# A change to a kernel

A Trainium2 kernel in Tile for eight cores. Each change is traced through the code before it is run; then its result is given, and at the end why.

## The inputs

From the reference program:

~~~python
kernel_name = 'mk_decoder_preln_d1_seqx_r8_658dee'
~~~

The reference program's inputs, by name, type and shape, before any split over the cores:

~~~text
x: bfloat16 [2, 512, 128]
ctx_768: bfloat16 [2, 32, 96]
L0_attn_W_attn: bfloat16 [128, 384]
L0_attn_b_attn: bfloat16 [384]
L0_attn_W_proj: bfloat16 [128, 128]
L0_attn_b_proj: bfloat16 [128]
L0_xattn_Wq: bfloat16 [128, 1024]
L0_xattn_Wk: bfloat16 [96, 1024]
L0_xattn_Wv: bfloat16 [96, 1024]
L0_xattn_Wo: bfloat16 [1024, 128]
L0_xattn_bo: bfloat16 [128]
L0_ffn_router_w: bfloat16 [8, 128]
L0_ffn_gate_w: bfloat16 [8, 352, 128]
L0_ffn_up_w: bfloat16 [8, 352, 128]
L0_ffn_down_w: bfloat16 [8, 128, 352]
~~~

## The kernel

This version passes the check below.

~~~python
import math
from contextlib import ExitStack
from concourse import mybir
import concourse.bass as bass
F32 = mybir.dt.float32
F32R = mybir.dt.float32r
F16 = mybir.dt.float16
BF = mybir.dt.bfloat16
U32 = mybir.dt.uint32
I32 = mybir.dt.int32
ACT = mybir.ActivationFunctionType
ALU = mybir.AluOpType
AX = mybir.AxisListType
EPS = 1e-5
RS8 = 8.0 ** -0.5
SAFE = 75.0
def input_shard_spec():
    eight = ("core_a", "core_b", "hbm")
    four = ("core_b", "hbm")
    return {
        "x": ("core_a", None, None),
        "ctx_768": ("core_a", None, None),
        "L0_xattn_Wq": (None, four),
        "L0_xattn_Wk": (None, four),
        "L0_xattn_Wv": (None, four),
        "L0_xattn_Wo": (four, None),
        "L0_ffn_gate_w": (eight, None, None),
        "L0_ffn_up_w": (eight, None, None),
        "L0_ffn_down_w": (eight, None, None),
    }
def kernel(tc, ins, outs):
    nc = tc.nc
    E = mybir.EngineType
    with tc.sbuf_pool(name="sb", bufs=1) as sb, tc.psum_pool(name="psM", bufs=3) as psM, \
            tc.psum_pool(name="psW", bufs=1) as psW:
        with tc.manual_schedule(engines={E.PE, E.DVE, E.Activation, E.Pool, E.SP}):
            body(tc, nc, ins, outs[0], sb, psM, psW)
def body(tc, nc, ins, out, sb, psM, psW):
    V, S, G, T = nc.vector, nc.scalar, nc.gpsimd, nc.tensor
    E = mybir.EngineType
    D = nc.sync
    x = ins["x"][0]
    groups = [list(range(8))]
    def t(name, shape, dt):
        return sb.tile(shape, dt, name=name)
    def pm(shape, dt, name):
        return psM.tile(shape, dt, name=name, tag="m")
    wqkv = t("wqkv", [128, 384], BF)
    D.dma_start(out=wqkv[:], in_=ins["L0_attn_W_attn"][:, :])
    S.preload_act_table_set("natural_log_exp_and_others")
    pid_a = S.partition_id()
    pid_v = V.partition_id()
    xo4 = t("xo4", [128, 4, 128], BF)
    D.dma_start(out=xo4[:], in_=x.rearrange("(p j) d -> p j d", j=4))
    xo = t("xo", [128, 1, 128], BF)
    xk = t("xk", [128, 4, 128], BF)
    D.dma_start(out=xk[:, 0:2, :], in_=x[0:256, :].rearrange("(k p) d -> p k d", k=2))
    D.dma_start(out=xk[:, 2:4, :], in_=x[256:512, :].rearrange("(k p) d -> p k d", k=2))
    brow = t("brow", [1, 640], BF)
    D.dma_start(out=brow[:, 0:384], in_=ins["L0_attn_b_attn"][None, :])
    ctx = t("ctx", [32, 96], BF)
    D.dma_start(out=ctx[:], in_=ins["ctx_768"][0])
    rw = t("rw", [8, 128], BF)
    D.dma_start(out=rw[:], in_=ins["L0_ffn_router_w"][:, :])
    cwq = t("cwq", [128, 256], BF)
    D.dma_start(out=cwq[:], in_=ins["L0_xattn_Wq"][:, :])
    cwk = t("cwk", [96, 256], BF)
    D.dma_start(out=cwk[:], in_=ins["L0_xattn_Wk"][:, :])
    cwv = t("cwv", [96, 256], BF)
    D.dma_start(out=cwv[:], in_=ins["L0_xattn_Wv"][:, :])
    cwo = t("cwo", [128, 2, 128], BF)
    D.dma_start(out=cwo[:], in_=ins["L0_xattn_Wo"].rearrange("(c p) f -> p c f", c=2))
    gn = t("gn", [88, 4, 128], BF)
    un = t("un", [88, 4, 128], BF)
    dn = t("dn", [128, 352], BF)
    D.dma_start(out=gn[:], in_=ins["L0_ffn_gate_w"][0].rearrange("(c p) h -> p c h", c=4))
    D.dma_start(out=un[:], in_=ins["L0_ffn_up_w"][0].rearrange("(c p) h -> p c h", c=4))
    D.dma_start(out=dn[:], in_=ins["L0_ffn_down_w"][0])
    wp = t("wp", [128, 128], BF)
    D.dma_start(out=wp[:], in_=ins["L0_attn_W_proj"][:, :])
    D.dma_start(out=brow[:, 384:512], in_=ins["L0_attn_b_proj"][None, :])
    D.dma_start(out=brow[:, 512:640], in_=ins["L0_xattn_bo"][None, :])
    bq, bv, bp, bo = brow[:, 0:128], brow[:, 256:384], brow[:, 384:512], brow[:, 512:640]
    idf = t("idf", [128, 128], F32)
    G.memset(idf[:], 0.0)
    G.affine_select(out=idf[:], in_=idf[:], compare_op=ALU.not_equal, fill=1.0, base=0,
                    pattern=[[-1, 128]], channel_multiplier=1)
    zb = t("zb", [128, 512], BF)
    G.memset(zb[:], 0.0)
    m3 = t("m3", [128, 4, 4], F32)
    G.memset(m3[:], 1.0)
    G.affine_select(out=m3[:], in_=m3[:], compare_op=ALU.is_ge, fill=0.0, base=0,
                    pattern=[[-8, 4], [-32, 4]], channel_multiplier=1)
    G.affine_select(out=m3[:], in_=m3[:], compare_op=ALU.is_ge, fill=0.0, base=7,
                    pattern=[[8, 4], [32, 4]], channel_multiplier=-1)
    mall = t("mall", [128, 4, 32], BF)
    G.memset(mall[:], 1.0)
    G.affine_select(out=mall[:], in_=mall[:], compare_op=ALU.is_ge, fill=0.0, base=0,
                    pattern=[[1, 4], [4, 32]], channel_multiplier=-1)
    blk = t("blk", [128, 16], BF)
    G.tensor_copy(blk[:], m3[:].rearrange("p a b -> p (a b)"))
    onesc = t("onesc", [128, 1], BF)
    G.memset(onesc[:], 1.0)
    iot = t("iot", [128, 8], F32)
    G.iota(iot[:], pattern=[[1, 8]], base=0, channel_multiplier=0, allow_small_or_imprecise_dtypes=True)
    kvd = t("kvd", [128, 4, 64], F16)
    G.memset(kvd[:], 0.0)
    wt = t("wt", [128, 736], BF)
    G.memset(wt[:, 704:736], 0.0)
    wd = t("wd", [128, 384], BF)
    G.memset(wd[96:128, 256:384], 0.0)
    pid_g = G.partition_id()
    mj = t("mj", [128, 1, 32], BF)
    G.tensor_copy(mj[:], mall[:, bass.ds(pid_g % 4, 1), :])
    cst = t("cst", [128, 2], F32)
    V.memset(cst[:, 0:1], EPS)
    V.memset(cst[:, 1:2], math.log(RS8))
    eps, lrs = cst[:, 0:1], cst[:, 1:2]
    onesr = t("onesr", [1, 128], BF)
    V.memset(onesr[:], 1.0)
    idb = t("idb", [128, 128], BF)
    idh = t("idh", [128, 128], F16)
    idr = t("idr", [128, 128], F32R)
    cm = t("cm", [128, 128], BF)
    V.tensor_copy(idb[:], idf[:])
    V.tensor_scalar(out=cm[:], in0=idf[:], scalar1=-1.0 / 128, scalar2=None, op0=ALU.add)
    P = [t(f"P{kb}", [128, 16, 128], BF) for kb in range(4)]
    V.memset(P[1][:, :, 0:32], 0.0)
    msk = t("msk", [128, 4], F32)
    V.tensor_reduce(out=msk[:], in_=m3[:], op=ALU.add, axis=AX.X)
    V.tensor_copy(idr[:], idf[:])
    V.tensor_copy(idh[:], idf[:])
    vh = t("vh", [128, 4, 16, 9], F16)
    V.memset(vh[:, :, :, 8:9], 1.0)
    G.memset(P[2][:, :, 0:64], 0.0)
    G.memset(P[3][:, :, 0:96], 0.0)
    wb = psW.tile([128, 512], F32, name="wb", tag="wb")
    def warm(n, w=512, o=0, dt=BF):
        z = zb[:].bitcast(dt)
        for _ in range(n):
            T.matmul(wb[:, o:o + w], lhsT=z[:, 0:128], rhs=z[:, 0:w], start=True, stop=True)
    st = t("st", [128, 5, 6], F32)
    mv = t("mv", [128, 5, 2], F32)
    lnv = t("lnv", [128, 5], F32)
    rsq = t("rsq", [128, 1], F32)
    rk8 = t("rk8", [128, 4], F32)
    rk = t("rk", [128, 4], F32)
    xT = t("xT", [128, 512], F32R)
    xoT = t("xoT", [128, 128], F32R)
    wc = t("wc", [128, 384], F32R)
    kT = t("kT", [128, 512], F32R)
    qr = t("qr", [128, 128], F32R)
    qz = t("qz", [128, 4, 128], F32R)
    pw0 = pm([128, 256], F32, "pw0")
    pw1 = pm([128, 128], F32, "pw1")
    pxo = pm([128, 128], BF, "pxo")
    with tc.psum_pool(name="psE", bufs=4) as psE:
        def pe(shape, dt, name):
            return psE.tile(shape, dt, name=name, tag="e")
        warm(3)
        T.matmul(pw1[:], lhsT=cm[:], rhs=wqkv[:, 0:128], start=True, stop=True)
        T.matmul(pw0[:], lhsT=cm[:], rhs=wqkv[:, 128:384], start=True, stop=True)
        S.copy(xo[:], xo4[:, bass.ds(pid_a % 4, 1), :])
        V.bn_stats(st[:, 4, :], xo4[:, bass.ds(pid_v % 4, 1), :].rearrange("p a d -> p (a d)"))
        V.tensor_copy(wc[:, 0:128], pw1[:])
        V.bn_aggr(mv[:, 4, :], st[:, 4, :])
        V.tensor_copy(wc[:, 128:256], pw0[:, 0:128])
        pxt = [pe([128, 2, 128], BF, f"pxt{a}") for a in range(2)]
        warm(3, 128)
        T.transpose(pxo[:], xo[:, 0, :], idb[:])
        for a in range(2):
            for b in range(2):
                T.transpose(pxt[a][:, b, :], xk[:, 2 * a + b, :], idb[:])
        S.copy(xoT[:], pxo[:])
        S.activation(out=lnv[:, 4:5], in_=mv[:, 4, 1:2], func=ACT.Ln, bias=eps)
        S.activation(out=rsq[:], in_=lnv[:, 4:5], func=ACT.Exp, scale=-0.5)
        S.copy(xT[:, 0:256], pxt[0][:].rearrange("p a b -> p (a b)"))
        S.copy(xT[:, 256:512], pxt[1][:].rearrange("p a b -> p (a b)"))
        for kb in range(4):
            V.bn_stats(st[:, kb, :], xk[:, kb, :])
        V.tensor_copy(wc[:, 256:384], pw0[:, 128:256])
        pk = [pe([128, 256], F32, f"pk{a}") for a in range(2)]
        pqr = pm([128, 128], F32, "pqr")
        pq = [pe([128, 1, 128], F32, f"pq{i}") for i in range(2)]
        warm(2, 128)
        T.matmul(pqr[:], lhsT=xoT[:], rhs=wc[:, 0:128], start=True, stop=True)
        for i in range(2):
            T.matmul(pq[i][:, 0, :], lhsT=bq, rhs=onesr[:], start=True, stop=False)
        T.matmul(pk[0][:], lhsT=wc[:, 128:256], rhs=xT[:, 0:256], start=True, stop=True)
        V.tensor_scalar(out=qr[:], in0=pqr[:], scalar1=rsq[:], scalar2=None, op0=ALU.mult)
        for kb in range(4):
            V.bn_aggr(mv[:, kb, :], st[:, kb, :])
        S.copy(kT[:, 0:256], pk[0][:])
        for i in range(2):
            T.matmul(pq[i][:, 0, :], lhsT=qr[:], rhs=idr[:], start=False, stop=True)
        T.matmul(pk[1][:], lhsT=wc[:, 128:256], rhs=xT[:, 256:512], start=True, stop=True)
        warm(2)
        S.activation(out=qz[:, 3, :], in_=pq[1][:, 0, :], func=ACT.Copy, scale=msk[:, 3:4])
        V.tensor_tensor(out=qz[:, 0:3, :], in0=pq[0][:].to_broadcast([128, 3, 128]),
                        in1=msk[:, 0:3].rearrange("p (c o) -> p c o", o=1).to_broadcast([128, 3, 128]), op=ALU.mult)
        V.tensor_copy(kT[:, 256:512], pk[1][:])
        S.activation(out=lnv[:, 0:4], in_=mv[:, 0:4, 1], func=ACT.Ln, bias=eps)
        S.activation(out=rk8[:], in_=lnv[:, 0:4], func=ACT.Exp, scale=-0.5, bias=lrs)
        S.activation(out=rk[:], in_=lnv[:, 0:4], func=ACT.Exp, scale=-0.5)
    ctT = t("ctT", [96, 32], BF)
    cqt = t("cqt", [128, 2, 128], F16)
    rwt = t("rwt", [128, 8], BF)
    rc = t("rc", [128, 8], F32)
    bT = t("bT", [128, 128], F32)
    abA = t("abA", [128, 128], F16)
    abB = t("abB", [128, 144], F16)
    bvc = t("bvc", [128, 1], F32)
    boc = t("boc", [128, 1], F32)
    abaA = t("abaA", [128, 8, 128], F16)
    abaB = t("abaB", [128, 8, 144], F16)
    aoA = t("aoA", [128, 4, 128], F16)
    aoB = t("aoB", [128, 4, 144], F16)
    wta = t("wta", [128, 8, 736], BF)
    wda = t("wda", [128, 8, 384], BF)
    every = t("every", [128, 8, 128], BF)
    def acc(o, lhsT, rhs, start=False):
        T.matmul(o, lhsT=lhsT, rhs=rhs, start=start, stop=False, skip_group_check=True)
    def base(rows, cols):
        acc(rows[:], onesr[:], bp, True)
        acc(cols[:], bp, onesr[:], True)
        acc(rows[:], idb[:], xo[:, 0, :])
        acc(cols[:], xo[:, 0, :], idb[:])
    def scores(kb, a):
        nq = 128 - 32 * kb
        ss = psS.tile([128, 2, 512], F32, name=f"ss{kb}{a}", tag="S")
        for r in range(2):
            rr = slice(64 * a + 32 * r, 64 * a + 32 * r + 32)
            T.matmul(ss[:, r, 0:4 * nq], lhsT=kT[rr, 128 * kb:128 * kb + 128], rhs=qz[rr, :, 32 * kb:128],
                     start=True, stop=True)
        S.activation(out=P[kb][:, 8 * a:8 * a + 8, 32 * kb:128].rearrange("p (r c) q -> p r c q", r=2),
                     in_=ss[:, :, 0:4 * nq].rearrange("p r (c q) -> p r c q", c=4), func=ACT.Exp,
                     scale=rk8[:, kb:kb + 1])
    def diag(kb, a, eng):
        dg = P[kb][:, 8 * a:8 * a + 8, 32 * kb:32 * kb + 32]
        eng.tensor_tensor(out=dg, in0=dg, in1=mj[:].to_broadcast([128, 8, 32]), op=ALU.mult)
    def av(kb, a, first, last):
        for h in range(8 * a, 8 * a + 8):
            T.matmul(pav[:, h, :], lhsT=P[kb][:, h, :], rhs=vh[:, kb, h, :],
                     start=first and h == 0, stop=last, skip_group_check=True)
    stack = ExitStack()
    cc = stack.enter_context(tc.collective(replica_groups=groups, shared_outs=[abaA[:], wta[:], abaB[:], wda[:], every[:]], sems=5))
    sA, sG, sB, sD, sE = cc.sems
    seq = [(kb, a) for kb in (1, 0, 2, 3) for a in range(2)]
    with tc.psum_pool(name="psS", bufs=2, reuse_waits="tile") as psS:
        scores(*seq[0])
        diag(*seq[0], G)
        scores(*seq[1])
        diag(*seq[1], G)
        pct = pm([128, 40], BF, "pct")
        T.transpose(pct[0:96, 0:32], ctx[:], idb[0:32, 0:32])
        T.transpose(pct[:, 32:40], rw[:], idb[0:8, 0:8])
        V.tensor_copy(ctT[:], pct[0:96, 0:32])
        V.tensor_copy(rwt[:], pct[:, 32:40])
        pv = pm([128, 4, 16, 8], F32, "pv")
        for kb in range(4):
            T.matmul(pv[:, kb].rearrange("p h d -> p (h d)"), lhsT=xT[:, 128 * kb:128 * kb + 128],
                     rhs=wc[:, 256:384], start=True, stop=True)
        V.tensor_tensor(out=vh[:, :, :, 0:8], in0=pv[:],
                        in1=rk[:].rearrange("p (k a b) -> p k a b", a=1, b=1).to_broadcast([128, 4, 16, 8]),
                        op=ALU.mult)
        pqt = pm([128, 2, 128], F32, "pqt")
        for c in range(2):
            T.matmul(pqt[:, c, :], lhsT=cwq[:, 128 * c:128 * c + 128], rhs=cm[:], start=True, stop=True)
        V.tensor_copy(cqt[:], pqt[:])
        warm(1)
        scores(*seq[2])
        diag(*seq[2], G)
        pkv = pm([128, 4, 32], F32, "pkv")
        for c in range(2):
            T.matmul(pkv[:, c, :], lhsT=cwk[:, 128 * c:128 * c + 128], rhs=ctT[:], start=True, stop=True)
            T.matmul(pkv[:, 2 + c, :], lhsT=cwv[:, 128 * c:128 * c + 128], rhs=ctT[:], start=True, stop=True)
        V.tensor_copy(kvd[0:64, :, 0:32], pkv[0:64, :, :])
        V.tensor_copy(kvd[64:128, :, 32:64], pkv[64:128, :, :])
        pgu = pm([128, 704], BF, "pgu")
        for c in range(4):
            T.transpose(pgu[:, 88 * c:88 * c + 88], gn[:, c, :], idb[0:88, 0:88])
        for c in range(4):
            T.transpose(pgu[:, 352 + 88 * c:440 + 88 * c], un[:, c, :], idb[0:88, 0:88])
        V.tensor_copy(wt[:, 0:704], pgu[:])
        scores(*seq[3])
        diag(*seq[3], G)
        pav = pm([128, 16, 9], F32, "pav")
        av(*seq[0], True, False)
        k2 = t("k2", [128, 512], BF)
        q2 = t("q2", [128, 4, 128], BF)
        kf, qf = kT[:].bitcast(F32), qz[:].bitcast(F32)
        pab = pm([128, 3, 128], F32, "pab")
        for c in range(2):
            T.matmul(pab[:, 2, 64 * c:64 * c + 64], lhsT=cwo[:, c, :], rhs=kvd[:, 2 + c, :], start=True, stop=True)
        for c in range(2):
            T.matmul(pab[:, 0, 64 * c:64 * c + 64], lhsT=cqt[:, c, :], rhs=kvd[:, c, :], start=True, stop=True)
        for c in range(2):
            T.matmul(pab[64 * c:64 * c + 64, 1, :], lhsT=kvd[:, 2 + c, :], rhs=cwo[:, c, :], start=True, stop=True)
        av(*seq[1], False, False)
        scores(*seq[4])
        V.tensor_copy(bT[:], pab[:, 2, :])
        V.tensor_scalar(out=abA[:], in0=pab[:, 0, :], scalar1=0.125, scalar2=None, op0=ALU.mult)
        V.tensor_copy(abB[:, 0:128], pab[:, 1, :])
        pwd = psW.tile([128, 512], F32, name="pwd", tag="wb")
        pcol, pbr = pwd[:, 16:26], pwd[:, 0:8]
        pdn = pwd[:, 64:256].bitcast(BF).rearrange("p (a b) -> p a b", a=3)
        T.matmul(pcol[:, 0:8], lhsT=cm[:], rhs=rwt[:], start=True, stop=True)
        T.matmul(pcol[:, 8:9], lhsT=bv, rhs=onesr[:, 0:1], start=True, stop=True)
        T.matmul(pcol[:, 9:10], lhsT=bo, rhs=onesr[:, 0:1], start=True, stop=True)
        V.tensor_copy(rc[:], pcol[:, 0:8])
        V.tensor_copy(bvc[:], pcol[:, 8:9])
        V.tensor_copy(boc[:], pcol[:, 9:10])
        cc.remote_dma_broadcast_einops(abaA[:], abA[:], remote_sem=sA, repeat="R p f -> S p R f")
        cc.remote_dma_broadcast_einops(wta[:], wt[:], remote_sem=sG, repeat="R p f -> S p R f")
        scores(*seq[5])
        diag(*seq[4], V)
        av(*seq[2], False, False)
        scores(*seq[6])
        px = pm([128, 128], F32, "px")
        pxT = pm([128, 128], F32, "pxT")
        base(px, pxT)
        scores(*seq[7])
        diag(*seq[5], V)
        av(*seq[3], False, False)
        av(*seq[4], False, False)
        av(*seq[5], False, False)
        diag(*seq[6], V)
        diag(*seq[7], V)
        S.activation(out=k2[:], in_=kf, func=ACT.Square)
        S.activation(out=q2[:], in_=qf, func=ACT.Square)
        av(*seq[6], False, True)
        av(*seq[7], False, True)
        T.matmul(pbr, lhsT=bT[:], rhs=rc[:], start=True, stop=True)
        for c, n in ((0, 128), (1, 128), (2, 96)):
            T.transpose(pdn[0:n, c, :], dn[:, 128 * c:128 * c + n], idb[:])
        rl = t("rl", [128, 16, 1], F32)
        V.reciprocal(rl[:], pav[:, :, 8:9])
        af = t("af", [128, 16, 8], F16)
        V.tensor_tensor(out=af[:], in0=pav[:, :, 0:8], in1=rl[:].to_broadcast([128, 16, 8]), op=ALU.mult)
        V.tensor_copy(abB[:, 128:136], pbr)
        V.tensor_tensor(out=abB[:, 136:144], in0=pbr, in1=abB[:, 128:136], op=ALU.subtract)
        V.tensor_copy(wd[:, 0:256], pdn[:, 0:2, :].rearrange("p a b -> p (a b)"))
        V.tensor_copy(wd[0:96, 256:384], pdn[0:96, 2, :])
        wb = psW.tile([128, 512], F32, name="wb2", tag="wb")
    with tc.psum_pool(name="psT", bufs=4, reuse_waits="tile") as psT:
        cc.wait_inc(sA, 16, acquire=[abaA[:]])
        own = bass.ds((pid_g // 4) * 4, 4)
        G.tensor_copy(aoA[:], abaA[:, own, :])
        cc.remote_dma_broadcast_einops(abaB[:], abB[:], remote_sem=sB, repeat="R p f -> S p R f")
        cc.remote_dma_broadcast_einops(wda[:], wd[:], remote_sem=sD, repeat="R p f -> S p R f")
        cc.wait_inc(sB, 16, acquire=[abaB[:]])
        G.tensor_copy(aoB[:], abaB[:, own, :])
        cc.wait_inc(sG, 16, acquire=[wta[:]])
        cc.wait_inc(sD, 16, acquire=[wda[:]])
        a2 = t("a2", [128, 4, 128], BF)
        S.activation(out=a2[:], in_=aoA[:], func=ACT.Square)
        def pT(shape, dt, name):
            return psT.tile(shape, dt, name=name, tag="t")
        pat = pT([128, 128], F16, "pat")
        T.transpose(pat[:], af[:].rearrange("p h d -> p (h d)"), idh[:])
        aT = t("aT", [128, 128], F16)
        S.activation(out=aT[:], in_=pat[:], func=ACT.Identity, bias=bvc[:])
        acc(px[:], aT[:], wp[:])
        acc(pxT[:], wp[:], aT[:])
        for kb in range(4):
            T.matmul(wb[:, 16 * kb:16 * kb + 16], lhsT=k2[:, 128 * kb:128 * kb + 128], rhs=blk[:], start=True, stop=True)
        for c in range(4):
            T.matmul(wb[:, 64:80], lhsT=q2[:, c, :], rhs=blk[:], start=c == 0, stop=c == 3)
        warm(1, 256, 128)
        def stats(n, src=px):
            s6 = t(f"s6{n}", [128, 6], F32)
            m2 = t(f"m2{n}", [128, 2], F32)
            V.bn_stats(s6[:], src[:])
            V.bn_aggr(m2[:], s6[:])
            return m2
        def rstd(n, m2):
            l = t(f"l{n}", [128, 1], F32)
            r = t(f"r{n}", [128, 1], F32)
            S.activation(out=l[:], in_=m2[:, 1:2], func=ACT.Ln, bias=eps)
            S.activation(out=r[:], in_=l[:], func=ACT.Exp, scale=-0.5)
            return r
        x1t = t("x1t", [128, 128], F16)
        S.copy(x1t[:], pxT[:])
        rs2 = rstd(2, stats(2))
        psc = [pT([128, 256], F32, f"psc{a}") for a in range(2)]
        for a in range(2):
            T.matmul(psc[a][:], lhsT=x1t[:], rhs=aoA[:, 2 * a:2 * a + 2, :], start=True, stop=True)
        x1f = t("x1f", [128, 128], F32)
        V.tensor_scalar(out=x1f[:], in0=pxT[:], scalar1=boc[:], scalar2=None, op0=ALU.add)
        plg = pm([128, 8], F32, "plg")
        acc(plg[:], x1f[:], rc[:], True)
        acc(px[:], onesr[:], bo)
        acc(pxT[:], bo, onesr[:])
        warm(3, 384, 128)
        cp = t("cp", [128, 16, 32], F32)
        cs = t("cs", [128, 16, 1], F32)
        cr = t("cr", [128, 16, 1], F32)
        cpn = t("cpn", [128, 16, 32], F16)
        hv = [slice(0, 8), slice(8, 16)]
        for a in range(2):
            S.activation(out=cp[:, hv[a], :], in_=psc[a][:].rearrange("p (h k) -> p h k", k=32), func=ACT.Exp,
                         scale=rs2[:])
        for a in range(2):
            V.tensor_reduce(out=cs[:, hv[a], :], in_=cp[:, hv[a], :], op=ALU.add, axis=AX.X)
        for a in range(2):
            V.reciprocal(cr[:, hv[a], :], cs[:, hv[a], :])
        for lo, hi in ((0, 8), (8, 12), (12, 16)):
            V.tensor_tensor(out=cpn[:, lo:hi, :], in0=cp[:, lo:hi, :], in1=cr[:, lo:hi, :].to_broadcast([128, hi - lo, 32]),
                            op=ALU.mult)
        for c in range(4):
            T.matmul(wb[:, 80 + c:81 + c], lhsT=a2[:, c, :], rhs=onesc[:], start=True, stop=True)
        gk = t("gk", [128, 4], F32)
        gcol = t("gcol", [128, 3], BF)
        g1 = t("g1", [1, 4], F32)
        g3 = t("g3", [3, 1], BF)
        seen = t("seen", [128, 2], F32)
        okf = t("okf", [1, 1], I32)
        V.tensor_reduce(out=gk[:], in_=wb[:, 0:64].rearrange("p (k h) -> p k h", h=16), op=ALU.max, axis=AX.X)
        V.tensor_reduce(out=gcol[:, 1:2], in_=wb[:, 64:80], op=ALU.max, axis=AX.X)
        V.tensor_reduce(out=gcol[:, 2:3], in_=wb[:, 80:84], op=ALU.max, axis=AX.X)
        G.tensor_tensor(out=gk[:], in0=gk[:], in1=rk8[:], op=ALU.mult)
        G.tensor_tensor(out=gk[:], in0=gk[:], in1=rk8[:], op=ALU.mult)
        pt = t("pt", [128, 4, 128], F16)
        for c in range(4):
            ppt = pT([128, 128], F16, f"ppt{c}")
            T.transpose(ppt[:], cpn[:, 4 * c:4 * c + 4, :].rearrange("p h k -> p (h k)"), idh[:])
            if c == 2:
                V.tensor_copy(pt[:, c, :], ppt[:])
            else:
                S.copy(pt[:, c, :], ppt[:])
        def logit(c):
            acc(plg[:], pt[:, c, :], aoB[:, c, 128:136])
            acc(plg[:], pt[:, c, :], aoB[:, c, 136:144])
        logit(0)
        for c in range(4):
            acc(px[:], pt[:, c, :], aoB[:, c, 0:128])
        for c in range(1, 4):
            logit(c)
        for c in range(4):
            acc(pxT[:], aoB[:, c, 0:128], pt[:, c, :])
        V.tensor_reduce(out=gcol[:, 0:1], in_=gk[:], op=ALU.max, axis=AX.X)
        mx8 = t("mx8", [128, 8], F32)
        ix8 = t("ix8", [128, 8], U32)
        ixf = t("ixf", [128, 1], F32)
        mnr = t("mnr", [128, 1], F16)
        emr = t("emr", [128, 8], F16)
        r3 = t("r3", [128, 1], F16)
        l3 = t("l3", [128, 1], F32)
        x3 = t("x3", [128, 1, 128], F16)
        x3c = t("x3c", [128, 128], F16)
        s63 = t("s63", [128, 6], F32)
        m3s = t("m3s", [128, 2], F32)
        V.bn_stats(s63[:], px[:])
        V.max(mx8[:], plg[:])
        V.bn_aggr(m3s[:], s63[:])
        V.max_index(ix8[:], mx8[:], plg[:])
        V.tensor_scalar(out=mnr[:], in0=m3s[:, 0:1], scalar1=-1.0, scalar2=None, op0=ALU.mult)
        V.tensor_copy(ixf[:], ix8[:, 0:1])
        S.activation(out=l3[:], in_=m3s[:, 1:2], func=ACT.Ln, bias=eps)
        S.activation(out=r3[:], in_=l3[:], func=ACT.Exp, scale=-0.5)
        S.preload_act_table(ACT.Silu)
        gT = pT([3, 2, 128], F32, "gT")
        T.matmul(gT[:], lhsT=gcol[:], rhs=idb[:].rearrange("p (a b) -> p a b", a=1).to_broadcast([128, 2, 128]), start=True,
                 stop=True)
        acc(pxT[:], mnr[:].to_broadcast([128, 128]), idh[:])
        warm(2, 128, 128, dt=F16)
        V.tensor_scalar(out=emr[:], in0=iot[:], scalar1=ixf[:], scalar2=None, op0=ALU.is_equal)
        V.tensor_reduce(out=g3[:], in_=gT[:, 0, :], op=ALU.max, axis=AX.X)
        psr = pm([128, 128], F32, "psr")
        T.matmul(psr[:], lhsT=r3[:].to_broadcast([128, 128]), rhs=idh[:], start=True, stop=True)
        V.tensor_copy(x3c[:], pxT[:])
        xe = t("xe", [128, 8, 128], F16)
        mk = t("mk", [128, 8, 128], BF)
        pmk = [pT([128, 2, 128], F32, f"pmk{i}") for i in range(4)]
        for i in range(4):
            for e in range(2):
                T.matmul(pmk[i][:, e, :], lhsT=emr[:, 2 * i + e:2 * i + e + 1].to_broadcast([128, 128]), rhs=idh[:],
                         start=True, stop=True)
        T.matmul(wb[0:1, 256:259], lhsT=g3[:], rhs=idb[0:3, 0:3], start=True, stop=True)
        V.tensor_copy(seen[:, 0:1], x3c[:, 0:1])
        V.tensor_tensor(out=x3[:, 0, :], in0=psr[:], in1=x3c[:], op=ALU.mult)
        V.tensor_copy(seen[:, 1:2], pmk[0][:, 1, 0:1])
        S.copy(mk[:, 6:8, :], pmk[3][:])
        for i in range(4):
            V.tensor_tensor(out=xe[:, 2 * i:2 * i + 2, :], in0=pmk[i][:] if i < 3 else mk[:, 6:8, :],
                            in1=x3[:].to_broadcast([128, 2, 128]), op=ALU.mult)
            if i < 3:
                S.copy(mk[:, 2 * i:2 * i + 2, :], pmk[i][:])
        V.tensor_copy(g1[:, 0:3], wb[0:1, 256:259])
        pg = [(pT if c else pm)([128, 128], F32, f"pg{c}") for c in range(3)]
        pu = [(pT if c else pm)([128, 128], F32, f"pu{c}") for c in range(3)]
        hs = t("hs", [128, 3, 128], F32)
        hh = t("hh", [128, 3, 128], BF)
        hhe = t("hhe", [128, 3, 8, 128], BF)
        def only(c, eng, lo, hi):
            eng.tensor_tensor(out=hhe[:, c, lo:hi, :], in0=mk[:, lo:hi, :],
                              in1=hh[:, c:c + 1, :].to_broadcast([128, hi - lo, 128]), op=ALU.mult)
        def mm(p, k, c, es):
            for e in es:
                T.matmul(p[c][:], lhsT=wta[:, e, k + 128 * c:k + 128 * c + 128], rhs=xe[:, e, :], start=e == 0,
                         stop=e == 7)
        def hid(c):
            V.tensor_tensor(out=hh[:, c, :], in0=pu[c][:], in1=hs[:, c, :], op=ALU.mult)
        for i in range(0, 8, 2):
            mm(pg, 0, 0, (i, i + 1))
            mm(pu, 352, 0, (i, i + 1))
        S.activation(out=hs[:, 0, :], in_=pg[0][:], func=ACT.Silu)
        for c in (1, 2):
            mm(pg, 0, c, range(8))
            S.activation(out=hs[:, c, :], in_=pg[c][:], func=ACT.Silu)
            mm(pu, 352, c, range(8))
        hid(0)
        only(0, G, 5, 8)
        V.tensor_tensor(out=g1[:, 3:4], in0=g1[:, 0:1], in1=g1[:, 1:2], op=ALU.mult)
        only(0, V, 0, 5)
        hid(1)
        only(1, G, 5, 8)
        V.scalar_tensor_tensor(out=g1[:, 3:4], in0=g1[:, 2:3], scalar=128.0, in1=g1[:, 3:4], op0=ALU.mult, op1=ALU.max)
        only(1, V, 0, 5)
        hid(2)
        only(2, G, 7, 8)
        V.tensor_scalar(out=okf[:], in0=g1[:, 3:4], scalar1=SAFE * SAFE, scalar2=None, op0=ALU.is_le)
        only(2, V, 0, 2)
        only(2, V, 2, 5)
        only(2, V, 5, 7)
        for c in range(3):
            for e in (range(8) if c < 2 else (0, 1, 2, 3, 4, 7, 5, 6)):
                T.matmul(px[:], lhsT=hhe[:, c, e, :], rhs=wda[:, e, 128 * c:128 * c + 128], start=False,
                         stop=(c == 2 and e == 6), skip_group_check=True)
        mine = t("mine", [128, 128], BF)
        V.tensor_copy(mine[:], px[:])
        def exact():
            S.preload_act_table_set("natural_log_exp_and_others")
            prk = pT([128, 4, 128], F32, "prk")
            for kb in range(4):
                T.matmul(prk[:, kb, :], lhsT=rk8[:, kb:kb + 1].to_broadcast([128, 128]), rhs=idf[:], start=True, stop=True)
            kn = t("kn", [128, 512], F32R)
            V.tensor_tensor(out=kn[:], in0=prk[:].rearrange("p a b -> p (a b)"), in1=kf, op=ALU.mult)
            kio = t("kio", [128, 512], F32)
            jt = t("jt", [128, 4], F32)
            jc = t("jc", [128, 1], F32)
            G.iota(kio[:], pattern=[[1, 512]], base=0, channel_multiplier=-4, allow_small_or_imprecise_dtypes=True)
            G.iota(jt[:], pattern=[[1, 4]], base=0, channel_multiplier=0, allow_small_or_imprecise_dtypes=True)
            G.tensor_copy(jc[:], jt[:, bass.ds(pid_g % 4, 1)])
            V.tensor_scalar(out=kio[:], in0=kio[:], scalar1=jc[:], scalar2=-1e10, op0=ALU.is_gt, op1=ALU.mult)
            sm = t("sm", [128, 512], F32)
            em = t("em", [128, 8], F32)
            ym = t("ym", [128, 8, 128], BF)
            emb = em[:].rearrange("p (e o) -> p e o", o=1)
            mx = t("mx", [128, 16], F32)
            pe_ = t("pe_", [128, 4, 128], F16)
            peT = t("peT", [128, 4, 128], F16)
            pa2 = pm([128, 16, 9], F32, "pa2")
            for h in range(16):
                r, c = h // 4, h % 4
                sx = pT([128, 512], F32, f"sx{h}")
                T.matmul(sx[:], lhsT=qz[32 * r:32 * r + 32, c, :], rhs=kn[32 * r:32 * r + 32, :], start=True, stop=True)
                V.tensor_tensor(out=sm[:], in0=sx[:], in1=kio[:], op=ALU.add)
                V.tensor_reduce(out=mx[:, h:h + 1], in_=sm[:], op=ALU.max, axis=AX.X)
                V.tensor_scalar(out=mx[:, h:h + 1], in0=mx[:, h:h + 1], scalar1=-1.0, scalar2=None, op0=ALU.mult)
                S.activation(out=pe_[:].rearrange("p a b -> p (a b)"), in_=sm[:], func=ACT.Exp, bias=mx[:, h:h + 1])
                pp = pT([128, 4, 128], F16, f"pp{h}")
                for kb in range(4):
                    T.transpose(pp[:, kb, :], pe_[:, kb, :], idh[:])
                V.tensor_copy(peT[:], pp[:])
                for kb in range(4):
                    T.matmul(pa2[:, h, :], lhsT=peT[:, kb, :], rhs=vh[:, kb, h, :], start=kb == 0 and h == 0,
                             stop=kb == 3, skip_group_check=True)
            V.reciprocal(rl[:], pa2[:, :, 8:9])
            V.tensor_tensor(out=af[:], in0=pa2[:, :, 0:8], in1=rl[:].to_broadcast([128, 16, 8]), op=ALU.mult)
            pat2 = pT([128, 128], F16, "pat2")
            T.transpose(pat2[:], af[:].rearrange("p h d -> p (h d)"), idh[:])
            S.activation(out=aT[:], in_=pat2[:], func=ACT.Identity, bias=bvc[:])
            qx = pm([128, 128], F32, "qx")
            qxT = pm([128, 128], F32, "qxT")
            base(qx, qxT)
            acc(qx[:], aT[:], wp[:])
            acc(qxT[:], wp[:], aT[:])
            S.copy(x1t[:], qxT[:])
            r2 = rstd("r2", stats("r2", qx))
            sx = pT([128, 512], F32, "sxc")
            T.matmul(sx[:], lhsT=x1t[:], rhs=aoA[:], start=True, stop=True)
            V.tensor_scalar(out=sm[:], in0=sx[:], scalar1=r2[:], scalar2=None, op0=ALU.mult)
            s16 = sm[:].rearrange("p (h k) -> p h k", k=32)
            m16 = mx[:].rearrange("p (h o) -> p h o", o=1)
            V.tensor_reduce(out=m16, in_=s16, op=ALU.max, axis=AX.X)
            V.tensor_tensor(out=s16, in0=s16, in1=m16.to_broadcast([128, 16, 32]), op=ALU.subtract)
            S.activation(out=cp[:], in_=s16, func=ACT.Exp)
            V.tensor_reduce(out=cs[:], in_=cp[:], op=ALU.add, axis=AX.X)
            V.reciprocal(cr[:], cs[:])
            V.tensor_tensor(out=cpn[:], in0=cp[:], in1=cr[:].to_broadcast([128, 16, 32]), op=ALU.mult)
            pp = pT([128, 4, 128], F16, "ppc")
            for c in range(4):
                T.transpose(pp[:, c, :], cpn[:, 4 * c:4 * c + 4, :].rearrange("p h k -> p (h k)"), idh[:])
            V.tensor_copy(pt[:], pp[:])
            V.tensor_scalar(out=x1f[:], in0=qxT[:], scalar1=boc[:], scalar2=None, op0=ALU.add)
            acc(qx[:], onesr[:], bo)
            acc(qxT[:], bo, onesr[:])
            lg2 = pm([128, 8], F32, "lg2")
            acc(lg2[:], x1f[:], rc[:], True)
            for c in range(4):
                acc(lg2[:], pt[:, c, :], aoB[:, c, 128:136])
                acc(lg2[:], pt[:, c, :], aoB[:, c, 136:144])
                acc(qx[:], pt[:, c, :], aoB[:, c, 0:128])
                acc(qxT[:], aoB[:, c, 0:128], pt[:, c, :])
            V.max(mx8[:], lg2[:])
            V.max_index(ix8[:], mx8[:], lg2[:])
            V.tensor_copy(ixf[:], ix8[:, 0:1])
            m3x = stats("r3x", qx)
            r3x = rstd("r3x", m3x)
            V.tensor_scalar(out=mnr[:], in0=m3x[:, 0:1], scalar1=-1.0, scalar2=None, op0=ALU.mult)
            acc(qxT[:], mnr[:].to_broadcast([128, 128]), idh[:])
            S.copy(x3[:, 0, :], qxT[:])
            V.tensor_scalar(out=emr[:], in0=iot[:], scalar1=ixf[:], scalar2=r3x[:], op0=ALU.is_equal, op1=ALU.mult)
            V.tensor_scalar(out=em[:], in0=iot[:], scalar1=ixf[:], scalar2=None, op0=ALU.is_equal)
            for i in range(2):
                pk_ = pT([128, 4, 128], F32, f"pk_{i}")
                for e in range(4):
                    T.matmul(pk_[:, e, :], lhsT=emr[:, 4 * i + e:4 * i + e + 1].to_broadcast([128, 128]), rhs=idh[:],
                             start=True, stop=True)
                V.tensor_tensor(out=xe[:, 4 * i:4 * i + 4, :], in0=pk_[:], in1=x3[:].to_broadcast([128, 4, 128]),
                                op=ALU.mult)
            S.preload_act_table(ACT.Silu)
            for c in range(3):
                gu = [pT([128, 128], F32, f"gu{c}{k}") for k in range(2)]
                for k in range(2):
                    for e in range(8):
                        o = 352 * k + 128 * c
                        T.matmul(gu[k][:], lhsT=wta[:, e, o:o + 128], rhs=xe[:, e, :], start=e == 0, stop=e == 7)
                S.activation(out=hs[:, c, :], in_=gu[0][:], func=ACT.Silu)
                V.tensor_tensor(out=hh[:, c, :], in0=gu[1][:], in1=hs[:, c, :], op=ALU.mult)
            for i in range(2):
                yy = pT([128, 4, 128], F32, f"yy{i}")
                for c in range(3):
                    T.matmul(yy[:], lhsT=hh[:, c, :], rhs=wda[:, 4 * i:4 * i + 4, 128 * c:128 * c + 128],
                             start=c == 0, stop=c == 2)
                V.tensor_tensor(out=ym[:, 4 * i:4 * i + 4, :], in0=yy[:],
                                in1=emb[:, 4 * i:4 * i + 4, :].to_broadcast([128, 4, 128]), op=ALU.mult)
            for e in range(8):
                T.matmul(qx[:], lhsT=idb[:], rhs=ym[:, e, :], start=False, stop=e == 7, skip_group_check=True)
            fix = t("fix", [128, 128], BF)
            V.tensor_copy(fix[:], qx[:])
            G.tensor_copy(mine[:], fix[:])
        ok = nc.values_load(okf[0:1, 0:1], engines=[E.PE, E.DVE, E.Activation, E.Pool], min_val=0, max_val=1)
        with tc.If(ok < 1):
            exact()
        cc.remote_dma_broadcast_einops(every[:], mine[:], remote_sem=sE, repeat="R p f -> S p R f")
        cc.wait_inc(sE, 16, acquire=[every[:]])
    stack.close()
    D.dma_start(out=out.rearrange("b (p r) f -> p b (r f)", r=4),
                in_=every[:].rearrange("p (b r) f -> p b (r f)", b=2))
~~~

## The check

Each version is built for the chip and then run in the instruction-level simulator with its race detector on. The run must end, and the outputs must be finite and agree with the reference within bounds. A version can fail by a data race, a semaphore race, a deadlock, NaN or inf, wrong values, a read of memory that it has not written, or a refusal by the build. The simulator fills memory that was never written with NaN and refuses most reads of bytes that still belong to an earlier tile. Tile gives a tile its slot at its first write; tiles of one tag take their slots in the order in which the code first writes them, while other ready work may be reordered; a deadlock over slots is found when the kernel is built.

## Change 1, to the kernel above

~~~diff
--- before.py
+++ after.py
@@ -225,6 +225,15 @@
         acc(cols[:], bp, onesr[:], True)
         acc(rows[:], idb[:], xo[:, 0, :])
         acc(cols[:], xo[:, 0, :], idb[:])
+    def last_scores():
+        ss = psS.tile([128, 2, 512], F32, name="ss3", tag="S")
+        for a in range(2):
+            for r in range(2):
+                rr = slice(64 * a + 32 * r, 64 * a + 32 * r + 32)
+                T.matmul(ss[:, a, 128 * r:128 * r + 128], lhsT=kT[rr, 384:512], rhs=qz[rr, :, 96:128], start=True, stop=True)
+        for a in range(2):
+            S.activation(out=P[3][:, 8 * a:8 * a + 8, 96:128], in_=ss[:, a, 0:256].rearrange("p (h q) -> p h q", q=32),
+                         func=ACT.Exp, scale=rk8[:, 3:4])
     def scores(kb, a):
         nq = 128 - 32 * kb
         ss = psS.tile([128, 2, 512], F32, name=f"ss{kb}{a}", tag="S")
@@ -315,11 +324,10 @@
         scores(*seq[5])
         diag(*seq[4], V)
         av(*seq[2], False, False)
-        scores(*seq[6])
+        last_scores()
         px = pm([128, 128], F32, "px")
         pxT = pm([128, 128], F32, "pxT")
         base(px, pxT)
-        scores(*seq[7])
         diag(*seq[5], V)
         av(*seq[3], False, False)
         av(*seq[4], False, False)
~~~

### Trace

1. Hunk 1 adds `last_scores()`: one `[128, 2, 512]` F32 tile `ss3`, tag "S" of `psS`; four matmuls into `ss[:, a, 128 * r:128 * r + 128]`; two Exp activations into `P[3]`. Hunk 2 puts `last_scores()` where `scores(*seq[6])` stood. The same hunk removes `scores(*seq[7])` after `base(px, pxT)`. No semaphore is named, and tag "S" gets seven tiles instead of eight.

2. Are the operand shapes legal? `lhsT=kT[rr, 384:512]` is 32 x 128. `rhs=qz[rr, :, 96:128]` is 32 x 4 x 32, so 128 columns. The output is 128 F32 columns, 512 bytes, inside one 2 KiB bank. For `kb=3` the old call had the same operands: `nq = 32`, `kT[rr, 384:512]`, `qz[rr, :, 96:128]`. Shapes agree.

3. Does each head land in its place? The old code read `p r (c q)` into heads `8a + 4r + c`. In the new code, column 128r + 32c + q of plane `a`, viewed as `(h q)` with q=32, gives h = 4r + c. First: a=0, r=0, c=0 is head 0. Middle: a=0, r=1, c=2 is column 192, h=6. Last: a=1, r=1, c=3 is column 224, h=7, head 15. `in_=ss[:, a, 0:256]` covers exactly the 256 columns written, so nothing unwritten is read. `P[3][:, :, 0:96]` is still zeroed by `G.memset`. The values map correctly.

4. Do the slots and bank total hold? `psM` has 3 banks and `psW` 1; `psS` has 2 slots of 2 banks, 4 in all. The total is 8. The seven "S" tiles alternate slots, so `ss3` takes the slot of the fifth, `ss20`, whose readers are the Exp of `scores(*seq[4])`. Those depend only on earlier work. No cycle arises, and the released slot of `ss21` is merely left free.

5. Are the consumers still after the producers? `diag(*seq[6], V)`, `diag(*seq[7], V)`, `av(*seq[6], ...)` and `av(*seq[7], ...)` all follow `last_scores()` in the code. Both halves of `P[3]` are written by then, and dependencies through `P[3]` are tracked.

6. Which banks do the four matmuls share? Each plane of `ss` is 512 F32, 2 KiB, one bank; call them X (a=0) and Y (a=1). The trips are:
   - a=0, r=0: array rows 0-31, X columns 0-127.
   - a=0, r=1: rows 32-63, X columns 128-255.
   - a=1, r=0: rows 64-95, Y columns 0-127.
   - a=1, r=1: rows 96-127, Y columns 128-255.

   In the old `scores`, the output was `ss[:, r, 0:4 * nq]`: rows 0-31 went to one bank and rows 32-63 to the other, and the second `a` had its own tile. The diff changes the plane index from `r` to `a`, so two row tiles now meet in one bank.

7. Can the two matmuls in X be in flight together, or does PE order separate them? The tensor engine page of the Trainium skill says matmuls on different 32-row strips run concurrently, with starts about 4 ns apart. The PSUM page adds that different row tiles may not access one bank at the same time, and that software must synchronise them. Disjoint columns do not help, since a collision goes by bank and quadrant; both outputs span all 128 partitions, so all four quadrants coincide. At 128 columns each, the streams overlap for most of their length. Nothing stands between the two `T.matmul` calls: no wait on the first's completion and no other engine's dependency. Tile gives two TensorE writes queue order only, which does not cover different row tiles. The suspicion stands, and Y repeats it.

8. Does `start=True` of the second matmul harm the first? It clears written bits over the bank, not data, and nothing later accumulates in `ss`. No fault there.

9. Could the first activation collide with PE writing Y? It reads X only, after its X writers, and Tile serialises same-bank pairs of different engines. Closed.

10. Weighing: layout, slots, coverage and consumers all close. The certain defect is step 7: adjacent concurrent matmuls from row tiles 0 and 32 write one PSUM bank with nothing ordering them. It is met at the first pair in `last_scores()`, ahead of any effect on values, so a PSUM bank conflict is the expected report. The residual doubt is whether the detector models row-tile concurrency for F32R operands.

Verdict before the run: it fails with a data race (chance of passing: 14 in 100).

### Result

The version failed with a data race.

~~~text
concourse.bass_interp.WorkerRaceCondition: Worker process crashed during simulation: 1 (exit code 1), 2 (exit code 1), 3 (exit code 1), 4 (exit code 1), 5 (exit code 1), 6 (exit code 1), 7 (exit code 1), 8 (exit code 1)
Worker 1 raised bass_rust.PsumBankConflict: PSUM bank conflict (core 0): PE WRITE(ss3_404) and the earlier PE WRITE(ss3_404) both use PSUM bank 4, partitions 0-31, and nothing orders them: the earlier instruction is PE instruction #160 and engine PE is only synchronized with PE instructions through #135. PSUM collision: two Tensor Engine matmuls from different row tiles (stationary operands at SBUF partitions 0 and 32, tiling mode 32x128) write the same PSUM bank quadrant (partitions 0-127 and 0-127) without ordering. The PE array runs different row tiles of one tiling mode concurrently; on tr [cut]
Prior Instruction I-405 :  PE Matmult wait:S[Activation_88]>=16 out=[dt.float32@ss3_404_set:[[1024, 128], [1, 128]]] in=[dt.float32r@qz_208_set+96:[[512, 32], [128, 4], [1, 32]], dt.float32r@kT_206_set+384:[[512, 32], [1, 128]]] start_tensor_calc=True stop_tensor_calc=True tile_size=(32, 128) tile_position=(0, 0)  layer=timed_kernel
Current Instruction I-406 :  PE Matmult out=[dt.float32@ss3_404_set+128:[[1024, 128], [1, 128]]] in=[dt.float32r@qz_208_set+16480:[[512, 32], [128, 4], [1, 32]], dt.float32r@kT_206_set+16768:[[512, 32], [1, 128]]] start_tensor_calc=True stop_tensor_calc=True tile_size=(32, 128) tile_position=(32, 0)  layer=timed_kernel
Prior Instruction Traceback:
File "kernel.py", line 37, in kernel
body(tc, nc, ins, outs[0], sb, psM, psW)
File "kernel.py", line 327, in body
last_scores()
File "kernel.py", line 233, in last_scores
T.matmul(ss[:, a, 128 * r:128 * r + 128], lhsT=kT[rr, 384:512], rhs=qz[rr, :, 96:128], start=True, stop=True)
E
~~~

## Trying a fix

Step 7 found this fault. PE instruction #160 (I-405, tile_position (0, 0)) and I-406 (tile_position (32, 0)) write bank 4 through `ss[:, a, 128 * r:128 * r + 128]`, with PE synchronized only through #135. Plane `a=1` repeats it with row tiles 64 and 96.

~~~diff
--- before.py
+++ after.py
@@ -231,8 +231,7 @@
             for r in range(2):
                 rr = slice(64 * a + 32 * r, 64 * a + 32 * r + 32)
-                T.matmul(ss[:, a, 128 * r:128 * r + 128], lhsT=kT[rr, 384:512], rhs=qz[rr, :, 96:128], start=True, stop=True)
-        for a in range(2):
-            S.activation(out=P[3][:, 8 * a:8 * a + 8, 96:128], in_=ss[:, a, 0:256].rearrange("p (h q) -> p h q", q=32),
-                         func=ACT.Exp, scale=rk8[:, 3:4])
+                T.matmul(ss[:, r, 0:128], lhsT=kT[rr, 384:512], rhs=qz[rr, :, 96:128], start=True, stop=True)
+            S.activation(out=P[3][:, 8 * a:8 * a + 8, 96:128].rearrange("p (r c) q -> p r c q", r=2),
+                         in_=ss[:, :, 0:128].rearrange("p r (c q) -> p r c q", c=4), func=ACT.Exp, scale=rk8[:, 3:4])
     def scores(kb, a):
         nq = 128 - 32 * kb
~~~

Each pair of row tiles gets separate banks. The second pair overwrites columns the first Exp reads, so PE must wait for that Exp, which waited for both first matmuls; this orders tiles 0 and 64, and 32 and 96. One tile `ss3` and seven "S" tiles remain, with the bank total at 8. Heads still land at 8a + 4r + c. The wait adds no cycle. A hidden fault at the later reuse of the banks by `psT` is the remaining risk, and it looks small. Chance of passing: 90 in 100.

The patched version passed the check.

The pass bears out that one tile `ss3` suffices once the two row tiles of each pair write different planes and PE waits for the first Exp before the second pair reuses both planes; the patched version was not run on a chip. This cures the fault. It gives up issuing all four matmuls ahead of both Exps. A second tag "S" tile for a=1 would keep that but undo the merge.

## Why change 1 failed

The PSUM page of the Trainium skill sets the rule: different row tiles may not access one bank at once, and software must order them. Before the change, `ss[:, r, 0:4 * nq]` gave each row tile of a call its own bank, and each `a` had its own tile.

A chip would be harmed: that page measured two row tiles in one bank × quadrant raising error 1004 at four or more columns per matmul, and these write 128. This kernel on a chip: not run.

The trace in hindsight. The verdict before the run was right. Step 6 decided it, by noting that the plane index went from `r` to `a`, and step 7 closed it, since queue order does not cover different row tiles. Both hold.

The result settles the doubt in step 10: the detector does model row tiles for F32R operands, as the message lists `dt.float32r` inputs with `tile_size=(32, 128)`. The failing run stopped at the X pair, so the Y pair of the same form was not reported, and the column layout of step 3 was never checked for values. The patched version passed with another layout, in which plane `r` holds the heads of row tile `r` of each half.

To carry over. When a change packs matmul outputs more tightly in PSUM, list for each bank and 32-partition quadrant the SBUF start partitions and tiling modes of the stationary operands: two different row tiles of one tiling mode that write the same quadrant of one bank need an ordering between them, even at disjoint columns.
